# Thinning the semaphore waits of the attention sweep across the sync, tensor, scalar and vector engines

A Trainium2 kernel in raw Bass, reviewed for correctness before it was run.

## The reference

~~~python
import numpy as np
import jax
import jax.numpy as jnp
def _softmax(x, axis=-1):
    return jax.nn.softmax(x, axis=axis)
def _gelu(x):
    return jax.nn.gelu(x, approximate=True)
def _silu(x):
    return jax.nn.silu(x)
def _sigmoid(x):
    return jax.nn.sigmoid(x)
def _layernorm(x, axis=-1, eps=1e-05):
    m = jnp.mean(x, axis=axis, keepdims=True)
    v = jnp.var(x, axis=axis, keepdims=True)
    return (x - m) / jnp.sqrt(v + eps)
def _scatter_add(tgt, idx, src, axis=0):
    return tgt.at[idx].add(src)
def _segment_sum(src, seg, n):
    return jax.ops.segment_sum(src, seg, n)
kernel_name = 'mk_gnn_preln_d2_gnn_r8_34df1c'
def setup_inputs(seed: int=0):
    np.random.seed(seed)
    _w = jnp.asarray
    def _rec_inputs():
        import jax
        import jax.numpy as jnp
        _gk = jax.random.key(seed)
        x = -0.0003713 + 1 * jax.random.normal(jax.random.fold_in(_gk, 1), (12500, 128), jnp.float32)
        src = jax.random.randint(jax.random.fold_in(_gk, 2), (200000,), 0, 12500, jnp.int32)
        dst = jnp.minimum((12500 * jax.random.uniform(jax.random.fold_in(_gk, 3), (200000,)) ** 2.0).astype(jnp.int32), 99999)
        _o = jnp.argsort(dst, stable=True)
        src = src[_o]
        dst = dst[_o]
        edge_attr_128 = 0.00013283 + 1.0001 * jax.random.normal(jax.random.fold_in(_gk, 12), (200000, 128), jnp.float32)
        edge_weight1 = jax.random.uniform(jax.random.fold_in(_gk, 14), (200000, 1), jnp.float32, 0.0, 0.999998)
        return (x, src, dst, edge_attr_128, edge_weight1)
    x, src, dst, edge_attr_128, edge_weight1 = _rec_inputs()
    def _L0_gnn_setup():
        import jax, jax.numpy as jnp
        import numpy as np
        N_NODES = 12500
        N_EDGES = 200000
        D = 128
        key = jax.random.key(seed)
        ks = jax.random.split(key, 6)
        feat = jax.random.normal(ks[0], (N_NODES, D), dtype=jnp.float32)
        src = jax.random.randint(ks[1], (N_EDGES,), 0, N_NODES, dtype=jnp.int32)
        dst = jax.random.randint(ks[2], (N_EDGES,), 0, N_NODES, dtype=jnp.int32)
        eps = jnp.zeros((1,), dtype=jnp.float32)
        scale = 1.0 / np.sqrt(D)
        W1 = jax.random.normal(ks[3], (D, D), dtype=jnp.float32) * scale
        b1 = jnp.zeros((D,), dtype=jnp.float32)
        W2 = jax.random.normal(ks[4], (D, D), dtype=jnp.float32) * scale
        b2 = jnp.zeros((D,), dtype=jnp.float32)
        return {'feat': feat, 'src': src, 'dst': dst, 'eps': eps, 'W1': W1, 'b1': b1, 'W2': W2, 'b2': b2}
    _L0_gnn_all = _L0_gnn_setup()
    _L0_gnn_in = {k: v for k, v in _L0_gnn_all.items() if k in ('eps', 'W1', 'b1', 'W2', 'b2')}
    del _L0_gnn_all
    def _L1_gnn_setup():
        import jax, jax.numpy as jnp
        import numpy as np
        N_NODES = 12500
        N_EDGES = 75000
        D = 128
        DE = 128
        EPS_LN = 1e-05
        EPS_SM = 1e-16
        key = jax.random.key(seed)
        ks = jax.random.split(key, 12)
        x = jax.random.normal(ks[0], (N_NODES, D), jnp.float32)
        edge_index = jax.random.randint(ks[1], (2, N_EDGES), 0, N_NODES, dtype=jnp.int64)
        edge_type = jax.random.uniform(ks[2], (N_EDGES, 1), jnp.float32)
        edge_vector = jax.random.normal(ks[3], (N_EDGES, DE), jnp.float32)
        s_t = 1.0 / np.sqrt(D + DE)
        s = 1.0 / np.sqrt(D)
        Wt = jax.random.normal(ks[4], (D + DE, D), jnp.float32) * s_t
        bt = jnp.zeros((D,), jnp.float32)
        Wq = jax.random.normal(ks[5], (D, D), jnp.float32) * s
        bq = jnp.zeros((D,), jnp.float32)
        Wk = jax.random.normal(ks[6], (D, D), jnp.float32) * s
        bk = jnp.zeros((D,), jnp.float32)
        Wv = jax.random.normal(ks[7], (D, D), jnp.float32) * s
        bv = jnp.zeros((D,), jnp.float32)
        gamma = jnp.ones((D,), jnp.float32)
        beta = jnp.zeros((D,), jnp.float32)
        return {'x': x, 'edge_index': edge_index, 'edge_type': edge_type, 'edge_vector': edge_vector, 'gamma': gamma, 'beta': beta, 'Wt': Wt, 'bt': bt, 'Wq': Wq, 'bq': bq, 'Wk': Wk, 'bk': bk, 'Wv': Wv, 'bv': bv}
    _L1_gnn_all = _L1_gnn_setup()
    _L1_gnn_in = {k: v for k, v in _L1_gnn_all.items() if k in ('gamma', 'beta', 'Wt', 'bt', 'Wq', 'bq', 'Wk', 'bk', 'Wv', 'bv')}
    del _L1_gnn_all
    return {'x': x, 'src': src, 'dst': dst, 'edge_attr_128': edge_attr_128, 'edge_weight1': edge_weight1, 'L0_gnn_eps': _L0_gnn_in['eps'], 'L0_gnn_W1': _L0_gnn_in['W1'], 'L0_gnn_b1': _L0_gnn_in['b1'], 'L0_gnn_W2': _L0_gnn_in['W2'], 'L0_gnn_b2': _L0_gnn_in['b2'], 'L1_gnn_gamma': _L1_gnn_in['gamma'], 'L1_gnn_beta': _L1_gnn_in['beta'], 'L1_gnn_Wt': _L1_gnn_in['Wt'], 'L1_gnn_bt': _L1_gnn_in['bt'], 'L1_gnn_Wq': _L1_gnn_in['Wq'], 'L1_gnn_bq': _L1_gnn_in['bq'], 'L1_gnn_Wk': _L1_gnn_in['Wk'], 'L1_gnn_bk': _L1_gnn_in['bk'], 'L1_gnn_Wv': _L1_gnn_in['Wv'], 'L1_gnn_bv': _L1_gnn_in['bv']}
def reference(x, src, dst, edge_attr_128, edge_weight1, L0_gnn_eps, L0_gnn_W1, L0_gnn_b1, L0_gnn_W2, L0_gnn_b2, L1_gnn_gamma, L1_gnn_beta, L1_gnn_Wt, L1_gnn_bt, L1_gnn_Wq, L1_gnn_bq, L1_gnn_Wk, L1_gnn_bk, L1_gnn_Wv, L1_gnn_bv):
    import jax
    import jax.numpy as jnp
    def _L0_gnn_ref(feat, src, dst, eps, W1, b1, W2, b2):
        import jax, jax.numpy as jnp
        import numpy as np
        N_NODES = 12500
        N_EDGES = 200000
        D = 128
        msgs = feat[src]
        neigh = jax.ops.segment_sum(msgs, dst, num_segments=N_NODES)
        rst = (1.0 + eps[0]) * feat + neigh
        h = jax.nn.relu(rst @ W1 + b1)
        h = h @ W2 + b2
        return jax.nn.relu(h)
    def _L1_gnn_ref(x, edge_index, edge_type, edge_vector, gamma, beta, Wt, bt, Wq, bq, Wk, bk, Wv, bv):
        import jax, jax.numpy as jnp
        import numpy as np
        N_NODES = 12500
        N_EDGES = 75000
        D = 128
        DE = 128
        EPS_LN = 1e-05
        EPS_SM = 1e-16
        d_sqrt = jnp.sqrt(jnp.asarray(D, x.dtype))
        residual = x
        mu = jnp.mean(x, axis=-1, keepdims=True)
        var = jnp.var(x, axis=-1, keepdims=True)
        h = (x - mu) / jnp.sqrt(var + EPS_LN) * gamma + beta
        src, dst = (edge_index[0], edge_index[1])
        x_j = h[src]
        x_i = h[dst]
        t = jax.nn.gelu(jnp.concatenate([x_j, edge_vector], axis=1) @ Wt + bt, approximate=False)
        q = x_i @ Wq + bq
        k = t @ Wk + bk
        attn = jnp.sum(k * q, axis=-1, keepdims=True)
        attn = attn * edge_type / d_sqrt
        m = jax.ops.segment_max(attn, dst, num_segments=N_NODES)
        e = jnp.exp(attn - m[dst])
        s = jax.ops.segment_sum(e, dst, num_segments=N_NODES)
        a = e / (s[dst] + EPS_SM)
        msg = a * (t @ Wv + bv)
        aggr = jax.ops.segment_sum(msg, dst, num_segments=N_NODES)
        return residual + jax.nn.gelu(aggr, approximate=False)
    edge_index = jnp.stack([src, dst])
    h = jnp.maximum(_layernorm(x, axis=-1), 0.0)
    x = x + _L0_gnn_ref(h, src, dst, L0_gnn_eps, L0_gnn_W1, L0_gnn_b1, L0_gnn_W2, L0_gnn_b2)
    h = jnp.maximum(_layernorm(x, axis=-1), 0.0)
    x = x + _L1_gnn_ref(h, edge_index, edge_weight1, edge_attr_128, L1_gnn_gamma, L1_gnn_beta, L1_gnn_Wt, L1_gnn_bt, L1_gnn_Wq, L1_gnn_bq, L1_gnn_Wk, L1_gnn_bk, L1_gnn_Wv, L1_gnn_bv)
    return x
_drawn_inputs = setup_inputs
def setup_inputs(seed=0):
    import zlib
    import numpy as np
    out = dict(_drawn_inputs(seed))
    spreads = {'L0_gnn_b1': (0.0, 0.8),
     'L0_gnn_b2': (0.0, 0.609),
     'L1_gnn_gamma': (1.0, 0.6),
     'L1_gnn_beta': (0.0, 0.8),
     'L1_gnn_bt': (0.0, 0.8),
     'L1_gnn_bq': (0.0, 0.8),
     'L1_gnn_bk': (0.0, 2.0),
     'L1_gnn_bv': (0.0, 0.8)}
    factors = {'edge_attr_128': 4.338, 'edge_weight1': 8.0, 'L1_gnn_Wq': 8.0, 'L1_gnn_Wk': 8.0}
    for name, (base, spread) in spreads.items():
        noise = np.random.default_rng([zlib.crc32(name.encode()), seed]).standard_normal(out[name].shape)
        drawn = base * np.exp(spread * noise) if base else spread * noise
        out[name] = jnp.asarray(drawn.astype(out[name].dtype))
    for name, factor in factors.items():
        out[name] = (out[name] * factor).astype(out[name].dtype)
    return out
~~~

## The kernel before

This version passed the check below.

Parts that the change does not touch are left out, as marked.

~~~python
from contextlib import ExitStack
import numpy as np
import concourse.bass as bass
from concourse import mybir
from concourse.alu_op_type import AluOpType as ALU
F32 = mybir.dt.float32
I32 = mybir.dt.int32
BF16 = mybir.dt.bfloat16
ACT = mybir.ActivationFunctionType
AX = mybir.AxisListType
P = 128
D = 128
N = 12500
E = 200000
WIN = 40
SUB = 2
BLOCK = P * SUB
BPC = 8
CHUNK = BPC * BLOCK
COLS = BPC * SUB
NCH = -(-E // CHUNK)
NBLK = NCH * BPC
QUADS = COLS // 4
CW = BPC * WIN
SPAN = 264
BIG = 1e30
FAR = 1e38
TILES = -(-(N + WIN) // P)
NP = TILES * P
PARTS = 4
WIDE = 96
QSPAN = SPAN - WIN + WIDE
NW = -(-(N + QSPAN) // P) * P
GT = 7
GROUPS = TILES // GT
GN = GT * P
HALF = GN // 2
PB = 112
KB = NBLK // PB
LN_EPS = 1e-5
SM_EPS = 1e-16
PEEL = 4
MID_PEEL = 8
RAW = 6
AHEAD = 4
NODE_PARTS = (6, 4, 4)
MT = 2
MW = MT * P
STEPS = 7
# ... lines 50 to 96 left out
def build_gnn(nc, a):
    with ExitStack() as ctx:
        def sb(name, shape, dt=F32):
            return ctx.enter_context(nc.sbuf_tensor(name, shape, dt))
        h0 = nc.dram_tensor("h0_rows", [NP, D], F32, kind="Internal").ap()
        res = nc.dram_tensor("residual_rows", [NP, D], F32, kind="Internal").ap()
        arow = nc.dram_tensor("source_rows", [NP, D], F32, kind="Internal").ap()
        qk = nc.dram_tensor("qk_cols", [D, NW], F32, kind="Internal").ap()
        ck = nc.dram_tensor("qk_bias_cols", [1, NW], F32, kind="Internal").ap()
        fades = nc.dram_tensor("fades", [2, SPAN], F32, kind="Internal").ap()
        first = nc.dram_tensor("first_starts", [1, NBLK + NCH], F32, kind="Internal").ap()
# ... lines 108 to 127 left out
        for k in ("weights_in", "spot_ready", "raw0_in", "raw1_in", "start_out", "start_in", "cleared", "rows_ready", "edge_in"):
            g[k] = ctx.enter_context(nc.semaphore(k))
        span = gin_sweeps(nc, a, g, h0, first, res, arow, qk, ck)
        with nc.sbuf_tensor("rows", [33, NW], F32) as rows:
            g["rows"] = rows
            attention_sweeps(nc, a, g, arow, qk, ck, fades, first, res, span)
class Stage:
    def __init__(self, nc, ctx, name):
        self.nc, self.ctx, self.name, self.sems = nc, ctx, name, []
    def sb(self, name, shape, dt=F32):
        return self.ctx.enter_context(self.nc.sbuf_tensor(f"{self.name}_{name}", shape, dt))
    def two(self, name, shape, dt=F32):
        return [self.sb(f"{name}{j}", shape, dt) for j in range(2)]
    def ps(self, name, shape=(P, 512)):
        return self.ctx.enter_context(self.nc.psum_tensor(f"{self.name}_{name}", list(shape), F32))
    def sem(self, name):
        s = self.ctx.enter_context(self.nc.semaphore(f"{self.name}_{name}"))
# ... lines 145 to 346 left out
def load_offsets(eng, regs, g, c):
    eng.load(regs, g["offset"][0:1, bass.ds(c * BPC, BPC)])
def window(eng, reg):
    return eng.snap(reg, min_val=0, max_val=N)
def inside(eng, reg):
# ... lines 352 to 381 left out
def gin_sweeps(nc, a, g, h0, first, res, arow, qk, ck):
    with ExitStack() as ctx:
        st = Stage(nc, ctx, "gin")
        W = {k: st.sb("w_" + k, [P, D]) for k in ("W1", "W2", "Wt", "Wq", "WkT", "b2", "bt")}
# ... lines 386 to 407 left out
        u_ps, y_ps = uy_bank[:, 0:MW], uy_bank[:, MW:2 * MW]
        t_ps, a_ps = ta_bank[:, 0:MW], ta_bank[:, MW:2 * MW]
        q_ps, k_ps, c_ps = qk_bank[:, 0:MW], qk_bank[:, MW:2 * MW], c_bank[0:1, 0:MW]
        z_ps = c_bank[:, MW:2 * MW]
# ... lines 412 to 414 left out
        held, lists_again = st.sem("held"), st.sem("lists_again")
        idx_in, gathered = ([st.sem(f"{k}_{n}") for n in range(4)] for k in ("idx_in", "gathered"))
        x_in, r_out, a_out, q_out = st.sem2("x_in"), st.sem2("r_out"), st.sem2("a_out"), st.sem2("q_out")
        hot_ready, sums_ready, added = st.sem("hot_ready"), st.sem("sums_ready"), st.sem("added")
        s1, s2 = moment_sems(st, "s1"), moment_sems(st, "s2")
        xg_in, h_out = ([st.sem(f"{x}_{u}") for u in range(4)] for x in ("xg_in", "h_out"))
        sg, sr, s0 = moment_sems(st, "sg"), moment_sems(st, "sr"), moment_sems(st, "s0")
        hg_ready, rows_normed = st.sem("hg_ready"), st.sem("rows_normed")
        names = ("h0n", "z_ps", "zT", "u_ps", "u_sb", "y_ps", "y_sb", "x1", "h2", "r", "hn", "t_ps", "hT", "a_ps", "a_sb",
                 "q_ps", "q_sb", "kc_ps", "k_sb", "c_sb")
        s = {k: st.sem("m_" + k) for k in names}
# ... lines 426 to 446 left out
        with nc.Fori(0, span + 1, WIN):
            with nc.Block() as block:
                @block.sync
                def _(sp):
# ... lines 451 to 453 left out
                    def first_lists():
                        for m in range(NCH - 4, NCH):
                            sp.wait_ge(gathered[m % 4], landed(Chunk(None, m)))
                        for n in range(1, 5):
                            sp.dma_start(idx[n % 4][:, :], src[n]).then_inc(lists_again, 16)
                    def step(a1, f, p0, p1, p2, r4, a5):
                        if a1 and (a1.at is None or a1.at > 4):
                            wait(sp, gathered[a1.k], landed(Chunk(a1.base, a1.n - 4)))
                            sp.dma_start(idx[a1.k][:, :], src[bass.ds(a1.c, 1)].rearrange("a p k -> p (a k)")).then_inc(idx_in[a1.k], 16)
                        if p0:
# ... lines 464 to 498 left out
                def _(gp):
                    def step(f, bk, p1, p2, r4, a5):
                        if f and f.at != 0:
# ... lines 502 to 508 left out
                            hold(gp, g, held, f.c - 1)
                            gather_chunk(gp, idx[f.k], a["x"] if f.at is not None and f.at < RAW else h0, hs[f.k], gathered[f.k],
                                         cols=range(AHEAD if f.at == 1 else 0, COLS))
                    over_stages(gp, step, 6, MID_PEEL)
                @block.tensor
                def _(pe):
                    spread_starts(pe, g, w, capped, bank)
                    def add_rows(bk):
                        c, j = bk.c, bk.j
                        wait(pe, gathered[bk.k], landed(bk))
                        if bk.at is not None and bk.at < RAW:
                            pe.wait_ge(rows_normed, COLS * (bk.at + 1))
                        wait(pe, hot_ready, c + 1)
                        wait(pe, added, (c - 1) * BPC)
                        for b in range(BPC):
                            for k in range(b * SUB, (b + 1) * SUB):
# ... lines 525 to 527 left out
                    def first_product(m):
                        at = spot(pe, u_reg, g, m.c)
                        wait(pe, added, (m.c + 1) * BPC)
                        wait(pe, s["u_sb"], m.c)
                        pe.matmul(u_ps, W["W1"][:, :], g["acc"][:, bass.ds(at, MW)], start=True, stop=False)
# ... lines 533 to 547 left out
                    def turn(m):
                        wait(pe, s["hn"], (m.c + 1) * MT)
                        wait(pe, s["hT"], m.c)
                        for t in range(MT):
                            mm = pe.transpose(t_ps[:, t * P:(t + 1) * P], hn[:, t, :], g["ident"][:, :])
                        mm.then_inc(s["t_ps"], 1)
                    def by_source(m):
                        wait(pe, s["hT"], m.c + 1)
# ... lines 556 to 581 left out
                def _(act):
# ... lines 583 to 616 left out
                    def affine(m):
                        wait(act, s["t_ps"], m.c + 1)
                        wait(act, s["q_ps"], m.c)
                        act.activation(hT[:, :], t_ps, ACT.Identity, bias=col["beta"][:, 0:1],
                                       scale=col["gamma"][:, 0:1]).then_inc(s["hT"], 1)
                    def query(m):
# ... lines 623 to 636 left out
                    def norm2(m):
                        wait(act, s2["shift"], m.c + 1)
                        wait(act, s["t_ps"], m.c)
                        for t in range(MT):
                            act.activation(hn[:, t, :], h2[:, t, :], ACT.Identity, bias=m2["shift"][:, t:t + 1],
# ... lines 642 to 674 left out
                def _(v):
# ... lines 676 to 683 left out
                    def edge_rows(n):
                        wait(v, gathered[n % 4], landed(Chunk(None, n)))
                        moments(v, [raw_row(n, k) for k in range(COLS)], mr, sr, n, w["tables"])
                        wait(v, rows_normed, COLS * n)
# ... lines 688 to 711 left out
                    def add_sums(bk):
                        load_bases(v, dve_regs, g, bk.c)
                        for b in range(BPC):
                            at = window(v, dve_regs[b])
                            if b == 0:
                                wait(v, sums_ready, bk.c + 1)
                            if b == 0:
                                wait(v, s["u_ps"], bk.c - 1)
                            wait(v, added, bk.c * BPC + b)
                            v.tensor_tensor(g["acc"][:, bass.ds(at, WIN)], g["acc"][:, bass.ds(at, WIN)],
                                            sums[bk.j][:, b * WIN:(b + 1) * WIN], ALU.add).then_inc(added, 1)
                    def step(f, bk, p1, p2, r4, a5):
                        if f:
# ... lines 725 to 754 left out
                    over_stages(v, step, 6, MID_PEEL)
                    v.wait_ge(added, NCH * BPC)
            st.renew()
        return span
def attention_sweeps(nc, a, g, arow, qk, ck, fades, first, res, span):
    with ExitStack() as ctx:
# ... lines 761 to 773 left out
        miss, attn = st.sb("miss", [P, COLS, WIN]), st.sb("attn", [P, COLS])
        biased = st.sb("biased", [P, COLS, WIN])
        masked = st.two("masked", [P, COLS, WIN])
        xm = st.sb("xm", [P, CW])
        bm = st.sb("bm", [2 * WIN, BPC // 2])
        mdiff, fade = st.sb("mdiff", [1, SPAN]), st.two("fade", [P, SPAN])
        e_hot = st.two("e_hot", [P, COLS, WIDE])
        pre_ps, t_ps = st.ps("pre_ps"), st.ps("t_ps")
        sc_ps = st.ps("sc_q", (P, 1024))
        xm_bank, row_bank = st.ps("xm_bank"), st.ps("row_bank")
        sum_ps, tot_ps = st.ps("sum_ps"), st.ps("tot_ps")
# ... lines 785 to 789 left out
        idx_in, qw_in, fade_in, fade_out = (st.sem2(x) for x in ("idx_in", "qw_in", "fade_in", "fade_out"))
        gathered = [[st.sem(f"gathered_{k}_{q}") for q in range(QUADS)] for k in range(4)]
        ev_in, edge_in = st.sem2("ev_in"), g["edge_in"]
        wgt_in = st.sem2("wgt_in")
        names = ("pre_ps", "tT_sb", "t_ps", "t_sb", "sc_q", "miss", "biased", "prod", "score", "attn", "masked", "xm", "xm_ps",
                 "bm", "bm_ps", "mold", "raised", "mnew_ps", "mdiff", "kept", "fade", "below", "e_hot",
                 "t_used", "sums_ps", "faded", "added", "sfaded", "sadded",
                 "took", "end_ps", "den", "rden", "end_gelu", "end_sum")
        s = {k: st.sem("a_" + k) for k in names}
        src = a["src_chunks"]
        sp_reg, last_reg, mid_reg = (e.alloc_register(x) for e, x in (
            (nc.sync, "att_sp"), (nc.vector, "att_last"), (nc.vector, "att_mid")))
        rr_reg, o_reg, end_reg = (e.alloc_register(x) for e, x in (
# ... lines 803 to 819 left out
        for j in range(2):
            nc.vector.memset(e_hot[j][:, :, :], 0.0).then_inc(cleared, 1)
        nc.vector.memset(wv[:, D:D + 1], 0.0).then_inc(cleared, 1)
        nc.vector.memset(bv[32:33, D:D + 1], 1.0).then_inc(cleared, 1)
        nc.vector.tensor_copy(g["spot"][:, :], g["spots"][0][:, :]).then_inc(cleared, 1)
        nc.vector.wait_ge(cleared, 7)
        nc.vector.wait_ge(rows_ready, 1)
        nc.vector.wait_ge(start_in, 16)
        with nc.Fori(0, span + 1, WIN):
            with nc.Block() as block:
                @block.sync
                def _(sp):
                    def loads(f):
                        c, h, j = f.c, f.h, f.j
                        if f.at == 0:
                            sp.wait_ge(w["tables"], 7)
                        load_span(sp, sp_reg, g, c)
                        k, uses = f.two_before
                        if f.at != 0:
                            for q in range(QUADS):
                                wait(sp, gathered[k][q], 64 * uses)
                            sp.dma_start(idx[j][:, :], src[bass.ds(c, 1)].rearrange("a p k -> p (a k)")).then_inc(idx_in[j], 16)
                        for half in range(2):
                            wait(sp, s["pre_ps"], QUADS * (c - 1) + 2 * half + 2)
                            sp.dma_start(evT[half][:, :],
                                         a["edge_attr_cols"][bass.ds(c, 1), :, half * CHUNK // 2:(half + 1) * CHUNK // 2].rearrange(
                                             "a d e -> d (a e)")).then_inc(ev_in[half], 16)
                        wait(sp, s["attn"], c - 1)
                        sp.dma_start(wgt[j][:, :], a["wgt_cols"][:, bass.ds(c * COLS, COLS)]).then_inc(wgt_in[j], 16)
                        wait(sp, s["sc_q"], QUADS * (c - 1))
                        at = window(sp, sp_reg)
                        sp.dma_start(qw[j][:, :], qk[:, bass.ds(at, QSPAN)]).then_inc(qw_in[j], 16)
                        wait(sp, s["biased"], BPC * (c - 1))
                        at = window(sp, sp_reg)
                        sp.dma_start(cw[j][:, :], ck[:, bass.ds(at, SPAN)].to_broadcast([P, SPAN])).then_inc(qw_in[j], 16)
                    def spread_fade(bk):
                        c, h, j = bk.c, bk.h, bk.j
                        wait(sp, fade_out[j], 16 * (h + 1))
                        sp.dma_start(fade[j][:, :], fades[j:j + 1, :].to_broadcast([P, SPAN])).then_inc(fade_in[j], 16)
                    def own_rows(e):
                        at = spot(sp, rr_reg, g, e.c)
                        wait_alone(sp, w["tables"], o_out[e.j], 16 * e.h)
                        sp.dma_start(rr[e.j][:, :, :], rows_at(res, at)).then_inc(rr_in[e.j], 16)
                    def store(e):
                        at = spot(sp, o_reg, g, e.c)
                        wait_alone(sp, w["tables"], o_out[1 - e.j], 16 * (e.h + e.j))
                        wait(sp, s["end_sum"], e.c + 1)
                        sp.dma_start(rows_at(a["out"], at), rr[e.j][:, :, :]).then_inc(o_out[e.j], 16)
                    def step(f, mid, late, last, c4, c5, c6):
                        if f:
                            loads(f)
                        if last:
                            spread_fade(last)
# ... lines 873 to 879 left out
                @block.gpsimd
                def _(gp):
                    def step(f, bk):
                        if f:
                            if f.at == 3:
                                gp.wait_ge(w["tables"], 7)
                            wait(gp, idx_in[f.j], 16 * (f.h + f.j))
                            wait(gp, s["t_used"], PARTS * (f.c - 3))
                            hold(gp, g, held, f.c)
                            for q in range(QUADS):
                                gather_chunk(gp, g["idx0"] if f.at == 0 else idx[f.j], arow, t[f.k], gathered[f.k][q],
                                             cols=range(4 * q, 4 * q + 4))
                    over_chunks(gp, step)
                @block.tensor
                def _(pe):
                    spread_starts(pe, g, w, capped, bank)
                    def turn_rows(f, q):
                        c, h, j = f.c, f.h, f.j
                        wait(pe, gathered[f.k][q], 64 * (f.g + 1))
                        wait(pe, s["tT_sb"], QUADS * c + q)
                        for k in range(4):
                            pe.matmul(pre_ps[:, k * P:(k + 1) * P], t[f.k][:, 4 * q + k, :], g["ident"][:, :], is_transpose=True,
                                      start=(k == 0), stop=False, skip_group_check=True)
                        if q % 2 == 0:
                            wait(pe, ev_in[q // 2], 16 * (c + 1))
                        pe.matmul(pre_ps[:, :], w_edge[:, :], evT[q // 2][:, 512 * (q % 2):512 * (q % 2 + 1)],
                                  start=False, stop=True, skip_group_check=True).then_inc(s["pre_ps"], 1)
                    def turn_gelu(f, q):
                        c = f.c
                        wait(pe, s["tT_sb"], QUADS * c + q + 1)
                        wait(pe, s["t_sb"], QUADS * c + q)
                        for k in range(4):
                            mm = pe.transpose(t_ps[:, k * P:(k + 1) * P], tT[q % 2][:, k * P:(k + 1) * P], g["ident"][:, :])
                        mm.then_inc(s["t_ps"], 1)
                    def scores(f, q):
                        c, h, j = f.c, f.h, f.j
                        if q == 0:
                            wait(pe, qw_in[j], 32 * (h + 1))
                            wait(pe, s["biased"], BPC * c)
                        for n in range(4 * q, 4 * q + 4):
                            if n % SUB == 0:
                                off = inside(pe, pe_regs[f.k][n // SUB])
                            o = 512 * (n // half) + (n % half) * WIN
                            mm = pe.matmul(sc_ps[:, o:o + WIDE], tT[q % 2][:, (n % 4) * P:(n % 4 + 1) * P],
                                           qw[j][:, bass.ds(off, WIDE)], start=True, stop=True)
                        mm.then_inc(s["sc_q"], 1)
                    def turn_scores(bk):
                        c = bk.c
                        wait(pe, s["xm"], c + 1)
                        wait(pe, s["bm"], c)
                        wait(pe, s["end_sum"], c - 3)
                        for k in range(BPC // 2):
                            mm = pe.transpose(xm_bank[0:2 * WIN, k * P:(k + 1) * P], xm[:, k * 2 * WIN:(k + 1) * 2 * WIN],
                                              g["ident"][:, :])
                        mm.then_inc(s["xm_ps"], 1)
                    def spread_maxima(bk):
                        c = bk.c
                        wait(pe, s["bm"], c + 1)
                        wait(pe, s["below"], BPC * c)
                        for k in range(BPC // 2):
                            mm = pe.matmul(row_bank[0:1, k * 2 * WIN:(k + 1) * 2 * WIN], bm[:, k:k + 1],
                                           g["ident"][0:2 * WIN, 0:2 * WIN], start=True, stop=True)
                        mm.then_inc(s["bm_ps"], 1)
                    def spread_running(bk):
                        wait(pe, s["raised"], BPC * (bk.c + 1))
                        pe.matmul(row_bank[:, 0:SPAN], g["ones"][0:1, :], mnew[:, :], start=True, stop=True).then_inc(s["mnew_ps"], 1)
                    def sums(bk):
                        c, h, j = bk.c, bk.h, bk.j
                        wait(pe, s["t_sb"], QUADS * (c + 1))
                        wait(pe, s["e_hot"], c + 1)
                        wait(pe, s["added"], c)
                        wait(pe, s["sadded"], c)
                        pe.matmul(sum_ps[:, 0:QSPAN], zeros[0:1, 0:P], zeros[:, :], start=True, stop=True, skip_group_check=True)
                        pe.matmul(tot_ps[0:33, 0:SPAN], zeros[0:1, 0:33], zeros[:, 0:SPAN], start=True, stop=True, skip_group_check=True)
                        for b in range(BPC):
                            off = inside(pe, pe_regs[bk.k][b])
                            for k in range(b * SUB, (b + 1) * SUB):
                                mm = pe.matmul(sum_ps[:, bass.ds(off, WIDE)], t[bk.k][:, k, :], e_hot[j][:, k, :],
                                               start=False, stop=True, skip_group_check=True)
                            if (b + 1) % (BPC // PARTS) == 0:
                                mm.then_inc(s["t_used"], 1)
                        for b in range(BPC):
                            off = inside(pe, pe_regs[bk.k][b])
                            for k in range(b * SUB, (b + 1) * SUB):
                                mm = pe.matmul(tot_ps[0:33, bass.ds(off, WIN)], g["ones"][:, 0:33], e_hot[j][:, k, 0:WIN],
                                               start=False, stop=True, skip_group_check=True)
                        mm.then_inc(s["sums_ps"], 1)
                    def end_products(e):
                        c = e.c
                        wait(pe, s["took"], 2 * (c + 1))
                        wait(pe, s["end_sum"], c)
                        for k in range(MT):
                            pe.matmul(end_ps[:, k, :], tc[:, k * P:(k + 1) * P], wv[:, :], start=True, stop=False)
                            mm = pe.matmul(end_ps[:, k, :], own_total[:, k * P:(k + 1) * P], bv[32:33, :], start=False, stop=True)
                        mm.then_inc(s["end_ps"], 1)
                    def step(f, mid, late, last, e):
                        if f:
                            load_offsets(pe, pe_regs[f.k], g, f.c)
                            turn_rows(f, 0)
                        if mid:
                            turn_scores(mid)
                        if f:
                            turn_rows(f, 1)
                            turn_gelu(f, 0)
                            scores(f, 0)
                        if mid:
                            spread_maxima(mid)
                        if e:
                            end_products(e)
                        if f:
                            turn_rows(f, 2)
                            turn_gelu(f, 1)
                            scores(f, 1)
                            turn_rows(f, 3)
                            turn_gelu(f, 2)
                            scores(f, 2)
                            turn_gelu(f, 3)
                            scores(f, 3)
                        if mid:
                            spread_running(mid)
                        if late:
                            sums(late)
                    over_stages(pe, step, 5, 2 * PEEL)
                @block.scalar
                def _(act):
                    def gelu(f, q):
                        wait(act, s["pre_ps"], QUADS * f.c + q + 1)
                        wait(act, s["t_ps"], QUADS * f.c + q - 1)
                        wait(act, s["sc_q"], QUADS * f.c + q - 1)
                        act.activation(tT[q % 2][:, :], pre_ps[:, :], ACT.Gelu).then_inc(s["tT_sb"], 1)
                    def copy_t(f, q):
                        wait(act, s["t_ps"], QUADS * f.c + q + 1)
                        act.activation(t[f.k][:, 4 * q:4 * q + 4, :].rearrange("p k d -> p (k d)"), t_ps[:, :],
                                       ACT.Copy).then_inc(s["t_sb"], 1)
                    def exps(bk):
                        c, h, j = bk.c, bk.h, bk.j
                        wait(act, s["mdiff"], c + 1)
                        wait(act, fade_out[1 - j], 16 * (h + j))
                        act.activation(fade_row[:, :], mdiff[:, :], ACT.Exp).then_inc(s["fade"], 1)
                        wait(act, s["below"], BPC * (c + 1))
                        wait(act, s["sums_ps"], c - 1)
                        act.activation(e_hot[j][:, :, 0:WIN], masked[j][:, :, :], ACT.Exp).then_inc(s["e_hot"], 1)
                        wait(act, s["fade"], c + 1)
                        wait(act, fade_in[j], 16 * h)
                        wait(act, s["sadded"], c - 1)
                        act.dma_start(fades[j:j + 1, :], fade_row[:, :]).then_inc(fade_out[j], 16)
                    def take(e):
                        at = spot(act, end_reg, g, e.c)
                        wait(act, s["end_ps"], e.c)
                        wait(act, s["added"], e.c + 1)
                        act.activation(tc[:, :], acc[:, bass.ds(at, MW)], ACT.Copy).then_inc(s["took"], 1)
                        wait(act, s["sadded"], e.c + 1)
                        act.activation(own_total[:, :], rows[32:33, bass.ds(at, MW)], ACT.Copy).then_inc(s["took"], 1)
                    def end_gelu(e):
                        wait(act, s["rden"], e.c + 1)
                        for k in range(MT):
                            act.activation(end_ps[:, k, 0:D], end_ps[:, k, 0:D], ACT.Gelu,
                                           scale=rden[:, k:k + 1]).then_inc(s["end_gelu"], 1)
                    def step(f, mid, late, last, e):
                        if f:
                            gelu(f, 0)
                            gelu(f, 1)
                            copy_t(f, 0)
                            gelu(f, 2)
                            copy_t(f, 1)
                            gelu(f, 3)
                        if e:
                            end_gelu(e)
                        if f:
                            copy_t(f, 2)
                            copy_t(f, 3)
# ... lines 1051 to 1056 left out
                def _(v):
# ... lines 1058 to 1063 left out
                    def score(f):
                        c, h, j = f.c, f.h, f.j
                        load_offsets(v, block_regs, g, c)
                        for b in range(BPC):
# ... lines 1068 to 1071 left out
                            if b % (BPC // 2) == 0:
                                wait(v, s["sc_q"], QUADS * c + (QUADS // 2 if b == 0 else QUADS))
                            cols, o = slice(b * SUB, (b + 1) * SUB), 512 * (b * SUB // half) + b * SUB % half * WIN
                            v.tensor_tensor(biased[:, cols, :], sc_ps[:, o:o + SUB * WIN].rearrange("p (s n) -> p s n", s=SUB),
                                            cw[j][:, bass.ds(off, WIN)].unsqueeze(1).to_broadcast([P, SUB, WIN]),
                                            ALU.add).then_inc(s["biased"], 1)
                        wait(v, s["miss"], c + 1)
                        wait(v, s["biased"], BPC * (c + 1))
                        v.scalar_tensor_tensor(biased[:, :, :], miss[:, :, :], 0.0, biased[:, :, :],
                                               ALU.is_equal, ALU.mult).then_inc(s["prod"], 1)
                        wait(v, s["prod"], c + 1)
                        v.tensor_reduce(attn[:, :], biased[:, :, :], AX.X, ALU.add).then_inc(s["score"], 1)
                        wait(v, s["score"], c + 1)
                        wait(v, wgt_in[j], 16 * (h + 1))
                        v.tensor_tensor(attn[:, :], attn[:, :], wgt[j][:, :],
                                        ALU.mult).then_inc(s["attn"], 1)
                        wait(v, s["attn"], c + 1)
                        wait(v, s["e_hot"], c - 1)
                        v.scalar_tensor_tensor(masked[j][:, :, :], miss[:, :, :], -FAR,
                                               attn[:, :].unsqueeze(2).to_broadcast([P, COLS, WIN]),
                                               ALU.mult, ALU.add).then_inc(s["masked"], 1)
                        wait(v, s["masked"], c + 1)
                        wait(v, s["xm_ps"], c)
                        x = by_b(masked[j][:, :, :])
                        v.tensor_tensor(win3(xm[:, :]), x[:, :, 0, :], x[:, :, 1, :], ALU.max).then_inc(s["xm"], 1)
                    def add_sums(last):
                        c, h, j = last.c, last.h, last.j
                        load_span(v, last_reg, g, c)
                        at = window(v, last_reg)
                        nodes, total = acc[:, bass.ds(at, SPAN)], rows[32:33, bass.ds(at, SPAN)]
                        wait(v, fade_in[j], 16 * (h + 1))
                        wait(v, s["took"], 2 * c)
                        wait(v, s["added"], c)
                        v.tensor_tensor(nodes, nodes, fade[j][:, :], ALU.mult).then_inc(s["faded"], 1)
                        wait(v, s["sadded"], c)
                        v.tensor_tensor(total, total, fade[j][32:33, :], ALU.mult).then_inc(s["sfaded"], 1)
                        wait(v, s["sums_ps"], c + 1)
                        wait(v, s["faded"], c + 1)
                        v.tensor_tensor(nodes, nodes, sum_ps[:, 0:SPAN], ALU.add).then_inc(s["added"], 1)
                        wait(v, s["sfaded"], c + 1)
                        v.tensor_tensor(total, total, tot_ps[32:33, 0:SPAN], ALU.add).then_inc(s["sadded"], 1)
                    def block_maxima(bk):
                        c = bk.c
                        wait(v, s["xm_ps"], c + 1)
                        wait(v, s["bm_ps"], c)
                        v.tensor_reduce(bm[:, :], xm_bank[0:2 * WIN, :].rearrange("p (k e) -> p k e", e=P), AX.X,
                                        ALU.max).then_inc(s["bm"], 1)
                    def raise_maxima(bk):
                        c = bk.c
                        load_span(v, mid_reg, g, c)
                        top = rows[0:1, bass.ds(window(v, mid_reg), SPAN)]
                        load_offsets(v, block_regs, g, c)
                        wait(v, s["kept"], c)
                        wait(v, s["mnew_ps"], c)
                        v.tensor_tensor(mnew[:, :], top, top, ALU.max).then_inc(s["mold"], 1)
                        for b in range(BPC):
                            some = mnew[0:1, bass.ds(inside(v, block_regs[b]), WIN)]
                            if b == 0:
                                wait(v, s["mold"], c + 1)
                                wait(v, s["bm_ps"], c + 1)
                            wait(v, s["raised"], BPC * c + b)
                            v.tensor_tensor(some, some, row_bank[0:1, b * WIN:(b + 1) * WIN], ALU.max).then_inc(s["raised"], 1)
                        wait(v, s["raised"], BPC * (c + 1))
                        wait(v, s["fade"], c)
                        v.tensor_tensor(mdiff[:, :], top, mnew[:, :], ALU.subtract).then_inc(s["mdiff"], 1)
                        wait(v, s["mdiff"], c + 1)
                        v.tensor_tensor(top, top, mnew[:, :], ALU.max).then_inc(s["kept"], 1)
                    def below_maxima(bk):
                        c, h, j = bk.c, bk.h, bk.j
                        for b in range(BPC):
                            off = inside(v, block_regs[b])
                            if b == 0:
                                wait(v, s["mnew_ps"], c + 1)
                                wait(v, s["xm"], c + 1)
                            cols = slice(b * SUB, (b + 1) * SUB)
                            v.tensor_tensor(masked[j][:, cols, :], masked[j][:, cols, :],
                                            row_bank[:, bass.ds(off, WIN)].unsqueeze(1).to_broadcast([P, SUB, WIN]),
                                            ALU.subtract).then_inc(s["below"], 1)
                    def end_inverse(e):
                        c = e.c
                        wait(v, s["end_gelu"], MT * c)
                        wait(v, s["end_ps"], c + 1)
                        v.tensor_scalar(den[:, :], end_ps[:, :, D], SM_EPS, None, ALU.add).then_inc(s["den"], 1)
                        wait(v, s["den"], c + 1)
                        v.reciprocal(rden[:, :], den[:, :]).then_inc(s["rden"], 1)
                    def end_sum(e):
                        wait(v, s["end_gelu"], MT * (e.c + 1))
                        wait(v, rr_in[e.j], 16 * (e.h + 1))
                        v.tensor_tensor(rr[e.j][:, :, :], end_ps[:, :, 0:D], rr[e.j][:, :, :], ALU.add).then_inc(s["end_sum"], 1)
                    def step(f, mid, late, last, e):
                        if last:
                            add_sums(last)
                        if f:
                            misses(f)
                        if mid:
                            block_maxima(mid)
                            raise_maxima(mid)
                        if e:
                            end_inverse(e)
                        if mid:
                            below_maxima(mid)
                        if e:
                            end_sum(e)
                        if f:
                            score(f)
                    over_stages(v, step, 5, 2 * PEEL)
                    v.wait_ge(s["added"], NCH)
                    v.wait_ge(s["sadded"], NCH)
                    v.wait_ge(s["kept"], NCH)
            st.renew()
def kernel(x, src, dst, edge_attr_128, edge_weight1, L0_gnn_eps, L0_gnn_W1, L0_gnn_b1, L0_gnn_W2, L0_gnn_b2,
# ... lines 1183 to 1208 left out
    a = {k: nc.dram_tensor("in_" + k, list(v.shape), mybir.dt.from_np(v.dtype), kind="ExternalInput").ap()
         for k, v in arrays.items()}
    a["out"] = nc.dram_tensor("out_rows", [NP, D], F32, kind="ExternalOutput").ap()
# ... lines 1212 to 1215 left out
~~~

## The change

The attention sweep carries many waits whose ordering is already carried by another wait, by a chain through a second engine, or by the in-order completion of one engine. The change drops those waits, moves a few to the one place where they still matter, and shares one window value between the `qw` and `cw` loads. Arithmetic, buffers and pipeline order stay as they were. The aim is fewer semaphore instructions per chunk on the queues of the sync, tensor, scalar and vector engines.

~~~diff
--- before.py
+++ after.py
@@ -835,23 +835,19 @@
                             sp.wait_ge(w["tables"], 7)
                         load_span(sp, sp_reg, g, c)
                         k, uses = f.two_before
                         if f.at != 0:
-                            for q in range(QUADS):
-                                wait(sp, gathered[k][q], 64 * uses)
+                            wait(sp, gathered[k][QUADS - 1], 64 * uses)
                             sp.dma_start(idx[j][:, :], src[bass.ds(c, 1)].rearrange("a p k -> p (a k)")).then_inc(idx_in[j], 16)
                         for half in range(2):
                             wait(sp, s["pre_ps"], QUADS * (c - 1) + 2 * half + 2)
                             sp.dma_start(evT[half][:, :],
                                          a["edge_attr_cols"][bass.ds(c, 1), :, half * CHUNK // 2:(half + 1) * CHUNK // 2].rearrange(
                                              "a d e -> d (a e)")).then_inc(ev_in[half], 16)
                         wait(sp, s["attn"], c - 1)
                         sp.dma_start(wgt[j][:, :], a["wgt_cols"][:, bass.ds(c * COLS, COLS)]).then_inc(wgt_in[j], 16)
-                        wait(sp, s["sc_q"], QUADS * (c - 1))
                         at = window(sp, sp_reg)
                         sp.dma_start(qw[j][:, :], qk[:, bass.ds(at, QSPAN)]).then_inc(qw_in[j], 16)
-                        wait(sp, s["biased"], BPC * (c - 1))
-                        at = window(sp, sp_reg)
                         sp.dma_start(cw[j][:, :], ck[:, bass.ds(at, SPAN)].to_broadcast([P, SPAN])).then_inc(qw_in[j], 16)
                     def spread_fade(bk):
                         c, h, j = bk.c, bk.h, bk.j
                         wait(sp, fade_out[j], 16 * (h + 1))
@@ -895,9 +891,10 @@
                     spread_starts(pe, g, w, capped, bank)
                     def turn_rows(f, q):
                         c, h, j = f.c, f.h, f.j
                         wait(pe, gathered[f.k][q], 64 * (f.g + 1))
-                        wait(pe, s["tT_sb"], QUADS * c + q)
+                        if q > 0:
+                            wait(pe, s["tT_sb"], QUADS * c + q)
                         for k in range(4):
                             pe.matmul(pre_ps[:, k * P:(k + 1) * P], t[f.k][:, 4 * q + k, :], g["ident"][:, :], is_transpose=True,
                                       start=(k == 0), stop=False, skip_group_check=True)
                         if q % 2 == 0:
@@ -905,9 +902,10 @@
                         pe.matmul(pre_ps[:, :], w_edge[:, :], evT[q // 2][:, 512 * (q % 2):512 * (q % 2 + 1)],
                                   start=False, stop=True, skip_group_check=True).then_inc(s["pre_ps"], 1)
                     def turn_gelu(f, q):
                         c = f.c
-                        wait(pe, s["tT_sb"], QUADS * c + q + 1)
+                        if q == QUADS - 1:
+                            wait(pe, s["tT_sb"], QUADS * (c + 1))
                         wait(pe, s["t_sb"], QUADS * c + q)
                         for k in range(4):
                             mm = pe.transpose(t_ps[:, k * P:(k + 1) * P], tT[q % 2][:, k * P:(k + 1) * P], g["ident"][:, :])
                         mm.then_inc(s["t_ps"], 1)
@@ -925,18 +923,15 @@
                         mm.then_inc(s["sc_q"], 1)
                     def turn_scores(bk):
                         c = bk.c
                         wait(pe, s["xm"], c + 1)
-                        wait(pe, s["bm"], c)
-                        wait(pe, s["end_sum"], c - 3)
                         for k in range(BPC // 2):
                             mm = pe.transpose(xm_bank[0:2 * WIN, k * P:(k + 1) * P], xm[:, k * 2 * WIN:(k + 1) * 2 * WIN],
                                               g["ident"][:, :])
                         mm.then_inc(s["xm_ps"], 1)
                     def spread_maxima(bk):
                         c = bk.c
                         wait(pe, s["bm"], c + 1)
-                        wait(pe, s["below"], BPC * c)
                         for k in range(BPC // 2):
                             mm = pe.matmul(row_bank[0:1, k * 2 * WIN:(k + 1) * 2 * WIN], bm[:, k:k + 1],
                                            g["ident"][0:2 * WIN, 0:2 * WIN], start=True, stop=True)
                         mm.then_inc(s["bm_ps"], 1)
@@ -944,11 +939,9 @@
                         wait(pe, s["raised"], BPC * (bk.c + 1))
                         pe.matmul(row_bank[:, 0:SPAN], g["ones"][0:1, :], mnew[:, :], start=True, stop=True).then_inc(s["mnew_ps"], 1)
                     def sums(bk):
                         c, h, j = bk.c, bk.h, bk.j
-                        wait(pe, s["t_sb"], QUADS * (c + 1))
                         wait(pe, s["e_hot"], c + 1)
-                        wait(pe, s["added"], c)
                         wait(pe, s["sadded"], c)
                         pe.matmul(sum_ps[:, 0:QSPAN], zeros[0:1, 0:P], zeros[:, :], start=True, stop=True, skip_group_check=True)
                         pe.matmul(tot_ps[0:33, 0:SPAN], zeros[0:1, 0:33], zeros[:, 0:SPAN], start=True, stop=True, skip_group_check=True)
                         for b in range(BPC):
@@ -966,9 +959,8 @@
                         mm.then_inc(s["sums_ps"], 1)
                     def end_products(e):
                         c = e.c
                         wait(pe, s["took"], 2 * (c + 1))
-                        wait(pe, s["end_sum"], c)
                         for k in range(MT):
                             pe.matmul(end_ps[:, k, :], tc[:, k * P:(k + 1) * P], wv[:, :], start=True, stop=False)
                             mm = pe.matmul(end_ps[:, k, :], own_total[:, k * P:(k + 1) * P], bv[32:33, :], start=False, stop=True)
                         mm.then_inc(s["end_ps"], 1)
@@ -1003,10 +995,8 @@
                 @block.scalar
                 def _(act):
                     def gelu(f, q):
                         wait(act, s["pre_ps"], QUADS * f.c + q + 1)
-                        wait(act, s["t_ps"], QUADS * f.c + q - 1)
-                        wait(act, s["sc_q"], QUADS * f.c + q - 1)
                         act.activation(tT[q % 2][:, :], pre_ps[:, :], ACT.Gelu).then_inc(s["tT_sb"], 1)
                     def copy_t(f, q):
                         wait(act, s["t_ps"], QUADS * f.c + q + 1)
                         act.activation(t[f.k][:, 4 * q:4 * q + 4, :].rearrange("p k d -> p (k d)"), t_ps[:, :],
@@ -1025,11 +1015,10 @@
                         act.dma_start(fades[j:j + 1, :], fade_row[:, :]).then_inc(fade_out[j], 16)
                     def take(e):
                         at = spot(act, end_reg, g, e.c)
                         wait(act, s["end_ps"], e.c)
-                        wait(act, s["added"], e.c + 1)
+                        wait(act, s["sadded"], e.c + 1)
                         act.activation(tc[:, :], acc[:, bass.ds(at, MW)], ACT.Copy).then_inc(s["took"], 1)
-                        wait(act, s["sadded"], e.c + 1)
                         act.activation(own_total[:, :], rows[32:33, bass.ds(at, MW)], ACT.Copy).then_inc(s["took"], 1)
                     def end_gelu(e):
                         wait(act, s["rden"], e.c + 1)
                         for k in range(MT):
@@ -1090,9 +1079,8 @@
                         v.scalar_tensor_tensor(masked[j][:, :, :], miss[:, :, :], -FAR,
                                                attn[:, :].unsqueeze(2).to_broadcast([P, COLS, WIN]),
                                                ALU.mult, ALU.add).then_inc(s["masked"], 1)
                         wait(v, s["masked"], c + 1)
-                        wait(v, s["xm_ps"], c)
                         x = by_b(masked[j][:, :, :])
                         v.tensor_tensor(win3(xm[:, :]), x[:, :, 0, :], x[:, :, 1, :], ALU.max).then_inc(s["xm"], 1)
                     def add_sums(last):
                         c, h, j = last.c, last.h, last.j
@@ -1100,11 +1088,9 @@
                         at = window(v, last_reg)
                         nodes, total = acc[:, bass.ds(at, SPAN)], rows[32:33, bass.ds(at, SPAN)]
                         wait(v, fade_in[j], 16 * (h + 1))
                         wait(v, s["took"], 2 * c)
-                        wait(v, s["added"], c)
                         v.tensor_tensor(nodes, nodes, fade[j][:, :], ALU.mult).then_inc(s["faded"], 1)
-                        wait(v, s["sadded"], c)
                         v.tensor_tensor(total, total, fade[j][32:33, :], ALU.mult).then_inc(s["sfaded"], 1)
                         wait(v, s["sums_ps"], c + 1)
                         wait(v, s["faded"], c + 1)
                         v.tensor_tensor(nodes, nodes, sum_ps[:, 0:SPAN], ALU.add).then_inc(s["added"], 1)
@@ -1112,18 +1098,16 @@
                         v.tensor_tensor(total, total, tot_ps[32:33, 0:SPAN], ALU.add).then_inc(s["sadded"], 1)
                     def block_maxima(bk):
                         c = bk.c
                         wait(v, s["xm_ps"], c + 1)
-                        wait(v, s["bm_ps"], c)
                         v.tensor_reduce(bm[:, :], xm_bank[0:2 * WIN, :].rearrange("p (k e) -> p k e", e=P), AX.X,
                                         ALU.max).then_inc(s["bm"], 1)
                     def raise_maxima(bk):
                         c = bk.c
                         load_span(v, mid_reg, g, c)
                         top = rows[0:1, bass.ds(window(v, mid_reg), SPAN)]
                         load_offsets(v, block_regs, g, c)
                         wait(v, s["kept"], c)
-                        wait(v, s["mnew_ps"], c)
                         v.tensor_tensor(mnew[:, :], top, top, ALU.max).then_inc(s["mold"], 1)
                         for b in range(BPC):
                             some = mnew[0:1, bass.ds(inside(v, block_regs[b]), WIN)]
                             if b == 0:
@@ -1141,16 +1125,14 @@
                         for b in range(BPC):
                             off = inside(v, block_regs[b])
                             if b == 0:
                                 wait(v, s["mnew_ps"], c + 1)
-                                wait(v, s["xm"], c + 1)
                             cols = slice(b * SUB, (b + 1) * SUB)
                             v.tensor_tensor(masked[j][:, cols, :], masked[j][:, cols, :],
                                             row_bank[:, bass.ds(off, WIN)].unsqueeze(1).to_broadcast([P, SUB, WIN]),
                                             ALU.subtract).then_inc(s["below"], 1)
                     def end_inverse(e):
                         c = e.c
-                        wait(v, s["end_gelu"], MT * c)
                         wait(v, s["end_ps"], c + 1)
                         v.tensor_scalar(den[:, :], end_ps[:, :, D], SM_EPS, None, ALU.add).then_inc(s["den"], 1)
                         wait(v, s["den"], c + 1)
                         v.reciprocal(rden[:, :], den[:, :]).then_inc(s["rden"], 1)
~~~

## The check

The check is the build for the chip, then a run in the instruction-level simulator with its race detector on. The run must end, and the outputs must be finite and agree with the reference within bounds. The ways it can end:

A. it passes
B. a data race: two accesses to the same memory (SBUF, PSUM or DRAM) that nothing orders, a PSUM bank conflict among them
C. a semaphore race: a wait that different increments can meet, or an increment or clear that is not ordered with a wait and can change what the wait sees
D. deadlock or hang: instructions wait on each other for ever, whether the build finds the cycle, the simulator stops, or the run times out
E. NaN or inf turns up in an output or on the way
F. wrong values: finite, but they differ from the reference by more than the check allows
G. a read of memory that was never written or still holds another tile's data, or an access out of bounds
H. the build refuses the kernel: no space, an operand or instruction that the hardware rules do not allow, or a check of the builder such as low-precision accumulation
I. the chip stops the program with an error

## The review, before the run

Stages are read as f = n, mid = n-1, late = n-2, last = n-3, e = n-4 at step n. The old `wait(pe, s["end_sum"], c - 3)` in `turn_scores` fits that. NCH is 98. Each removed wait needs a replacement in every step, including the drain, where `f` and then `mid` are absent.

**Closed**
- `idx[j]` reload: only the last quad's wait is left here. But `loads(c-1)` already waited for `pre_ps` ≥ QUADS*(c-1), and `turn_rows(c-2, q)` waited on every `gathered` quad. Covered.
- `qw`/`cw` reload: `attn` ≥ c-1 comes after the vector engine waited for `sc_q` = QUADS*(c-1) and `biased` = BPC*(c-1). Covered. The shared `at` is the same register.
- `turn_rows(c, 0)`: `turn_gelu(c-1, 3)` waited for `tT_sb` = QUADS*c. `turn_gelu` q = 0..2 follows `turn_rows(q+1)`, which waits for the same count.
- `gelu` overwriting `tT[q % 2]`: `turn_rows(q)` is issued after `scores(q-2)`, across the chunk boundary too. `pre_ps` therefore covers both dropped waits.
- `xm`, `bm`, `mnew`: `block_maxima(c-1)`, `raise_maxima(c-1)` and `below_maxima(c-1)` waited on `xm_ps`, `bm_ps` and `mnew_ps` respectively. The `xm` wait in `below_maxima` is covered through `xm_ps`.
- `rden`: `end_sum(c-1)` waited for `end_gelu` = MT*c.
- `added` replaced by `sadded` in `sums` and `take`, and `below` replaced by `bm` in `spread_maxima`: these lean on in-order completion of the vector engine. `t_sb` in `sums` leans on the scalar engine only for the last chunk, since otherwise `turn_gelu(c+1, 0)` waited for it. PE code already relies on this by incrementing on the last `mm` only. Acceptable, but not proven for the other engines.
- Deadlock: every remaining wait existed before or is met earlier. `take` on `sadded` adds no cycle. Semaphore counts are unchanged.
- Shapes, dtypes and numerics are untouched.

**Least trusted: `end_ps` in `end_products`**

`end_ps` is a single buffer. The named PSUM tensors already fill all eight banks, so it overlays one, apparently `xm_bank`. PE writes it in `end_products(e)`. The scalar engine rewrites it in `end_gelu`, and the vector engine reads it last in `end_sum`. The change removes `wait(pe, s["end_sum"], c)`, which ordered `end_products(c)` after `end_sum(c-1)`.

In steady state a substitute exists. At PE step c+4, `turn_scores(mid = c+3)` waits for `xm` = c+4. That `xm` is made by `score(c+3)` at vector step c+3, after `end_sum(c-1)`.

In the drain it does not. `mid` last exists at step 98, so at steps 99, 100 and 101 PE runs `end_products` for chunks 95, 96 and 97 with no `turn_scores` before it. Only `wait(pe, s["took"], 2 * (c + 1))` remains.

`took(c)` comes from `take(c)`, which must run at the scalar engine's step c+3, since the visible start of its step holds no `take` before `end_gelu(e)`. `take(c)` waits for `end_ps` ≥ c and `sadded` ≥ c+1. At vector step c+3, `add_sums(last = c)` runs first and `end_sum(e = c-1)` later, so `sadded(c)` precedes that `end_sum`. `below` at step 98 also precedes it. Having `end_gelu(c-1)` finished does not help, because `end_sum` starts after it.

So the PE write for chunk 95 is unordered with the vector read for chunk 94, and likewise 96/95 and 97/96. `end_sum` also waits on the `rr_in` DMA, which itself waits on an earlier output store. In the short drain steps it can really be late, and then it would read the next chunk's product. The two accesses also share a bank and quadrants, which the Trainium skill's PSUM page treats as a collision between engines.

No other PE wait ahead of an `end_products` in steps 99 to 101 reaches the `end_sum` that it needs. In step 99 the `sums(late)` waits come after `end_products`, and they name `e_hot` and `sadded`, both too early for `end_sum` of chunk 95. `end_sum` is now awaited only by `store` on the sync engine.

Chances: A 0.12, B 0.80, C 0.02, D 0.01, E 0.01, F 0.02, G 0.01, H 0.005, I 0.005

Forecast: B

## The result

The version failed with a data race.

~~~text
PsumBankConflict: PSUM bank conflict (core 0): PE WRITE(attention_xm_bank) and the earlier DVE READ(attention_xm_bank) both use PSUM bank 4, partitions 0-31, and nothing orders them: the earlier instruction is DVE instruction #7534 and engine PE is only synchronized with DVE instructions through #7533. Two engines may not access one 2048-byte PSUM bank within the same 32-partition quadrant at the same time, reads included and whether or not their bytes overlap (here partitions 0-127 on DVE and 0-127 on PE): the bank is one single-ported RAM per partition and the hardware does not arbitrate. On trn2 the NEFF runs to completion and NRT reports TRAINIUM_NC_ERROR_TYPE_PSUM_COLLISION (NRT_EXEC_COMPLETED_WITH_ERR, code 1004), a colliding read can return corrupted data and a colliding Activation or DVE write is mostly dropped; measured for every pairing of a PE write, an Activation read or write and a DVE read or write in one block, clean across quadrants and across banks. Order the two with a semaphore wait, or put them on different banks. (neuron-cc's scheduler fences such pairs, in a pass concourse does not run; Tile serializes the accesses to each PSUM bank.)
Prior Instruction I-15177 : DVE TensorTensor wait:S[attention_rr_in_0]>=768 out=[dt.float32@attention_rr0_set:[[256, 128], [1, 256]]] in=[dt.float32@attention_xm_bank_set:[[512, 128], [129, 2], [1, 128]], dt.float32@attention_rr0_set:[[256, 128], [1, 256]]] op=AluOpType.add  update:S[attention_a_end_sum]++1
Current Instruction I-10693 :  PE Matmult wait:S[attention_a_took]>=192 out=[dt.float32@attention_xm_bank_set:[[512, 128], [1, 129]]] in=[dt.float32@attention_wv_set:[[129, 128], [1, 129]], dt.float32@attention_tc_set:[[256, 128], [1, 128]]] start_tensor_calc=True stop_tensor_calc=False tile_size=(128, 128) tile_position=(0, 0) 
  Fi
~~~

## The repair

A later version passed the same check. Against the failing version:

~~~diff
--- before.py
+++ after.py
@@ -954,18 +954,20 @@
                         for b in range(BPC):
                             off = inside(pe, pe_regs[bk.k][b])
                             for k in range(b * SUB, (b + 1) * SUB):
                                 mm = pe.matmul(tot_ps[0:33, bass.ds(off, WIN)], g["ones"][:, 0:33], e_hot[j][:, k, 0:WIN],
                                                start=False, stop=True, skip_group_check=True)
                         mm.then_inc(s["sums_ps"], 1)
                     def end_products(e):
                         c = e.c
                         wait(pe, s["took"], 2 * (c + 1))
+                        if e.at is not None and e.at >= NCH - 3:
+                            pe.wait_ge(s["end_sum"], c)
                         for k in range(MT):
                             pe.matmul(end_ps[:, k, :], tc[:, k * P:(k + 1) * P], wv[:, :], start=True, stop=False)
                             mm = pe.matmul(end_ps[:, k, :], own_total[:, k * P:(k + 1) * P], bv[32:33, :], start=False, stop=True)
                         mm.then_inc(s["end_ps"], 1)
                     def step(f, mid, late, last, e):
                         if f:
                             load_offsets(pe, pe_regs[f.k], g, f.c)
                             turn_rows(f, 0)
                         if mid:
~~~

## Why

The fault is the removal of one line from `end_products`: `wait(pe, s["end_sum"], c)`. PE refills `end_ps` for chunk c there, and `end_sum` on the vector engine is the last reader of the same buffer for chunk c-1. The tool's access patterns show that `end_ps` lies in `xm_bank`: the vector read is `[[512, 128], [129, 2], [1, 128]]` of `attention_xm_bank_set`.

The message gives both chunks.

- The PE matmul waits for `S[attention_a_took]>=192`. The code waits for `2 * (c + 1)`, so c = 95.
- The vector instruction waits for `S[attention_rr_in_0]>=768`. The code waits for `16 * (e.h + 1)` on slot 0, so h = 47 and the chunk is 2*47 + 0 = 94.

PE's write for chunk 95 is therefore not ordered after the vector read for chunk 94.

Why this pair and no earlier one follows from the pipeline. NCH is 98 (200000 edges in chunks of 2048, rounded up). At step n, `f` is chunk n, `mid` is n-1, `last` is n-3 and `e` is n-4.

At step c+4 in the steady state, PE runs `turn_scores` for chunk c+3 before `end_products` for chunk c. It holds `wait(pe, s["xm"], c + 1)`, which asks for c+4 there. The vector engine makes that increment in `score` of chunk c+3, after `end_sum` of chunk c-1 in the same step. That chain carried the order once the direct wait was gone.

For chunk 94 (step 98) `mid` is chunk 97, the last one. At step 99 `mid` is absent, so `turn_scores` does not run and only the `took` wait stands before the write for chunk 95.

`took` reaches back through `take` to `wait(act, s["sadded"], e.c + 1)`. `add_sums` of chunk 95 comes first in vector step 98, while `end_sum` of chunk 94 comes after it in that step. The tool's numbers agree that the read lies outside that order: PE is synchronised with the vector engine through #7533, and the read is #7534.

By the same count chunks 96 and 97 (steps 100 and 101) lose the order too. The report shows only the first pair.

The repair adds these lines:

`if e.at is not None and e.at >= NCH - 3:`
`pe.wait_ge(s["end_sum"], c)`

NCH - 3 is 95, so the wait covers exactly chunks 95, 96 and 97. A count of c needs the `end_sum` increments of chunks 0 to c-1, which is the missing order. This is a cure, not a silencing: PE now cannot start the write until the read has signalled. It adds no cycle, since `end_sum` of chunk c-1 waits for nothing made by `end_products` of chunk c.

No other removed wait is put back, among them `wait(pe, s["end_sum"], c - 3)` in `turn_scores`. That one is covered whenever `turn_scores` runs, by the same `xm` chain. The repaired version passed without the others, so the checker had no need of them.

The evidence does not settle which wait brought PE as far as #7533, because part of the scalar engine's step is left out. Nor does it show whether the two accesses would really have overlapped in time. It also does not show whether putting back the removed line for every chunk would pass in this version (not run).

## On a chip

It can do harm on a chip: the Trainium skill's page "PSUM — Partial Sum Buffer" says that a PE write and a VectorE read in one bank and quadrant at the same time raise `PSUM_COLLISION` (status 1004), and that colliding reads mostly return wrong data. By the code, a read that came wholly after the write would instead take chunk 95's product for chunk 94's output. Whether the timing on a chip would produce either case is shown by nothing above.

## The review in hindsight

The review was right in letter, place and chunk. The deciding step was to test each removed wait in the drain as well as in the steady state: "at steps 99, 100 and 101 PE runs `end_products` for chunks 95, 96 and 97 with no `turn_scores` before it." It first named the substitute, the `xm` wait, and then asked in which steps that substitute exists.

It also followed `took` back to `sadded` and placed that before `end_sum` in the vector engine's step, with which the tool's instruction numbers are consistent. The overlay of `end_ps` on a bank was inferred from the count of PSUM tensors, marked as apparent, and confirmed by the access pattern in the message.

One statement is right but given with half of its ground: that `take(c)` "must run at the scalar engine's step c+3". The visible start of the step shows that it comes before `end_gelu(c)` of the following step. That it comes no earlier follows from its own `wait(act, s["end_ps"], e.c)`: PE meets that count in its step c+3, after `turn_rows(f, 1)` has waited for that step's `gelu(f, 0)`. The conclusion does not depend on the second half.

## What to carry to other kernels

When a wait is dropped from a software pipeline because another wait implies it, name the substitute and list the steps in which it executes. The first and last steps, where some stages are absent, need their own check: here the substitute belonged to a stage that ends three steps earlier than the stage it protected. A buffer laid over a PSUM bank of another stage needs its last reader ordered before the next PE write in every trip. Here a wait restored for the drain trips alone passed the check, because the `xm` chain carries the order in the other trips; elsewhere that has to be shown trip by trip.
